# A change to a kernel

A Trainium2 kernel in raw Bass. Each change is traced through the code before it is run; then its result is given, and at the end why.

## The inputs

The reference program's inputs, by name, type and shape:

~~~text
L0_attn_x: float32 [2, 1024, 128]
L0_attn_Wq: float32 [128, 128]
L0_attn_Wk: float32 [128, 128]
L0_attn_Wv: float32 [128, 128]
L0_attn_Wbeta: float32 [128, 32]
L0_attn_bbeta: float32 [32]
L0_attn_Wo: float32 [128, 128]
L0_attn_bo: float32 [128]
L0_attn_ln_gamma: float32 [128]
L0_attn_ln_beta: float32 [128]
L0_ffn_router_w: float32 [8, 128]
L0_ffn_w1: float32 [8, 128, 512]
L0_ffn_w2: float32 [8, 512, 128]
L0_c: float32 [2, 128]
L0_wmod: float32 [128, 768]
~~~

## The kernel

This version passes the check below. Parts that the changes do not touch are left out, as marked.

~~~python
import numpy as np
import concourse.bass as bass
from concourse import mybir
from contextlib import ExitStack
F32 = mybir.dt.float32
BF16 = mybir.dt.bfloat16
U32 = mybir.dt.uint32
ALU = mybir.AluOpType
ACT = mybir.ActivationFunctionType
AX = mybir.AxisListType
P = 128
B, S, DM = 2, 1024, 128
H, DH, C = 16, 8, 2
HC = H * C
ROPE_HALF = DH // 2
# ... lines 16 to 22 left out
LOGIT_MAX = float(np.log(0.999 / 0.001))
TG = 4
GPB = S // (TG * P)
GROUPS = B * GPB
BLK = 32
BPT = P // BLK
SUB = 8
NSUB = BLK // SUB
# ... lines 31 to 38 left out
GT = TG * P
# ... lines 40 to 53 left out
           ("qbias", NSUB), ("later", P), ("hmask", HG), ("smask", SW), ("tri", P), ("spread", P), ("tile_half", TG * 2 * BPT), ("blk", BPT),
# ... lines 55 to 61 left out
WALL = 3 * DM + HC
# ... lines 63 to 103 left out
        self.sem, self.per, self.ahead = sem, per, per if ahead else 0
    def now(self, step, k=None):
        return step * self.per + (self.ahead + (self.per if k is None else k))
    def before(self, step, k=None):
# ... lines 108 to 111 left out
        self.g, self.step, self.lo, self.hi = g, step, lo, hi
# ... lines 113 to 116 left out
def program(nc, x_d, wall_d, wo_d, rows_d, rwt_d, w1_d, w2_d, ct_d, wmod_d, const_d, bo_d, out_d):
# ... lines 118 to 128 left out
    with ctx:
# ... lines 130 to 140 left out
        K = {n: const[:, s] for n, s in COL.items()}
# ... lines 142 to 146 left out
        ones_row = sb("ones_row", [1, P])
        vec_row = sb("vec_row", [1, ROWV])
        bias_row = sb("bias_row", [1, TG * HC])
        wall = sb("wall", [P, WALL])
        wo = sb("wo", [P, DM])
        rwt = sb("rwt", [P, NE])
        wmod = sb("wmod", [P, 6 * DM])
# ... lines 154 to 156 left out
        c_silu = sb("c_silu", [P, B])
        c_rep = sb("c_rep", [P, B, P])
        modc = sb("modc", [P, 4, GROUPS])
# ... lines 160 to 190 left out
        hT = sb("hT", [P, GT])
# ... lines 192 to 194 left out
        zl = sb("zl", [P, TG, HC])
        ze = sb("ze", [P, TG, HC])
        rate = sb("rate", [P, TG, HC])
        sums = sb("sums", [P, TG * 2, BPT])
        fk = sb("fk", [P, TG, HC, NSUB])
        ex = sb("ex", [P, 3 * TG * HC])
        dec = sb("dec", [P, 2, TG * 2 * BPT])
        fq = sb("fq", [P, TG * HC, NSUB])
# ... lines 203 to 271 left out
        last_id = sb("last_id", [NE, 1])
        last_b = sb("last_b", [NE, 1])
        last_idx = sb("last_idx", [NE, 2], U32)
# ... lines 275 to 280 stand in the diff
        T7 = ps[:, 7, :]
        O_ps = ps[:, 6, 0:H * E1]
        Z_ps = ps[:, 4, 0:TG * HC]
        T7_top = ps[:, 7, 256:512]
        U_ps = ps[:, 7, 0:2 * BPT * PW].rearrange("p (a j w) -> p a j w", a=2, w=PW)
        s_ident = sem("identity_in")
        s_const, s_wall, s_vec, s_c, s_wmod = sem("const_in"), sem("wall_in"), sem("vec_in"), sem("c_in"), sem("wmod_in")
# ... lines 288 to 295 left out
        s_modc, s_modc_sb = sem("modc_ps"), sem("modc_done")
# ... lines 297 to 300 left out
        s_trib = sem("tri_done")
# ... lines 302 to 306 left out
        dec_done = event("decays_kept", 1)
# ... lines 308 to 315 left out
        hT_done = event("hT_done", 1)
        proj = event("proj_ps", TG)
        logits = event("decay_logits_ps", 1)
        raw_done = event("raw_done", TG)
# ... lines 320 to 322 left out
        sum_ps = event("block_rates_ps", 1)
        sums_done = event("block_rates", 1)
        expo_ps = event("exponents_ps", 2)
        fk_done = event("fk_done", 1)
        ex_done = event("ex_done", 1, "act")
# ... lines 328 to 346 left out
        scored = event("heads_scored", TG, "pe")
# ... lines 348 to 352 left out
        att_ps = event("attention_ps", TG, "pe")
# ... lines 354 to 358 left out
        o_ps = event("wo_ps", 1, "pe")
# ... lines 360 to 364 left out
        h2_ps = event("h2_rows_ps", 1)
# ... lines 366 to 404 left out
        def whole(g):
            return Part(g, g, 0, TG, (T6, T7, T4, T7_top, T4))
        half_a = Part(GROUPS - 1, GROUPS - 1, 0, TG // 2, (T4, T5, T4, T4, T5))
        half_b = Part(GROUPS - 1, GROUPS, TG // 2, TG, (T6, T7, T6, T6, T7))
# ... lines 409 to 414 stand in the diff
            return ps[:, 6 + (u * CT + a) % 2, :]
        def rows_made(e, a):
            return a + 1 + (a > last_at(e))
        def output_gate(g):
            return gate_b[:].rearrange("p b g c -> p (b g) c")[:, g:g + 1, :].to_broadcast([P, TG, DM])
        def id_table(name, p):
            return K[name].rearrange("p (g t k) -> p g t k", g=GROUPS, k=TOPK)[:, p.g, p.lo:p.hi]
# ... lines 422 to 427 left out
        @block.sync
        def _(sp):
            sp.dma_start(X[:, 0].rearrange("p (t c) -> p t c", c=DM), x_v[0]).then_inc(s_x0, 16)
# ... lines 431 to 437 stand in the diff
            sp.dma_start(rwt[:], rwt_d).then_inc(s_small, 16)
            sp.dma_start(bo_col[:], bo_d).then_inc(s_bo, 16)
            sp.dma_start(X[:, 1:].rearrange("p g (t c) -> p (g t) c", c=DM),
# ... lines 441 to 489 left out
        def _(pool):
            g_ = nc.gpsimd
            g_.memset(one_neg[:], -1.0).then_inc(s_ms, 1)
            g_.memset(ones_row[:], 1.0).then_inc(s_ms, 1)
# ... lines 494 to 497 left out
            def dispatch(p, lo, hi):
                if lo == p.lo:
                    pool.wait_ge(s_filled, 16 * 18)
                    pool.wait_ge(row_done.sem, row_done.now(p.step))
                    pool.wait_ge(idx_done.sem, idx_done.now(p.step))
                    pool.wait_ge(wrow_done.sem, wrow_done.now(p.step))
                    pool.wait_ge(prow_done.sem, prow_done.now(p.step))
                apart(pool)
                for t in range(lo, hi):
                    for k in range(TOPK):
                        pool.indirect_dma_start(disp_d, bass.IndirectOffsetOnAxis(ap=idx[:, p.g, t, k:k + 1], axis=0),
                                                row[:, p.g, t, k, :], None, bounds_check=ROWS - 1, oob_is_err=False).then_inc(s_scat, 16)
            def group_table(v, g, tiles=TG):
                return v[:].rearrange("p b g c -> p (b g) c")[:, bass.ds(g, 1), :].to_broadcast([P, tiles, DM])
            def rows_of(v, g):
                return v[:, bass.ds(g, 1), :].rearrange("p g (t c) -> p (g t) c", c=DM)
            def residual_bias(g):
# ... lines 515 to 517 left out
                g_.tensor_tensor(x_, x_, group_table(attn_b, g), ALU.add).then_inc(xb_done.sem, 1)
            def keys_decayed(g):
                pool.wait_ge(phi_done.sem, phi_done.now(g))
                pool.wait_ge(ex_done.sem, ex_done.now(g))
                for t in range(TG):
                    f = ex[:, (2 * TG + t) * HC:(2 * TG + t + 1) * HC].rearrange("p (h c) -> p h c", c=C)
                    g_.tensor_tensor(ks[:, t], phi[:, t, H:2 * H, :].unsqueeze(2).to_broadcast([P, H, C, DH]),
                                     f.unsqueeze(3).to_broadcast([P, H, C, DH]), ALU.mult).then_inc(ks_done.sem, 1)
            pool.wait_ge(s_const, 16)
            keys_decayed(0)
            residual_bias(0)
            for g in range(GROUPS - 1):
                pool.wait_ge(u_ps.sem, u_ps.now(g))
# ... lines 531 to 540 stand in the diff
                for a in range(lo, hi):
                    pool.wait_ge(r_done[u].sem, r_done[u].now(i, rows_made(2 * i + u, a)))
                    apart(pool)
                    pool.indirect_dma_start(pair_d, bass.IndirectOffsetOnAxis(ap=meta[:, u, a, 0:1].bitcast(U32), axis=0),
# ... lines 545 to 555 left out
            last_rows_out(0)
            rows_out(1, NE // 2 - 1, 0, FA)
            last_rows_out(1)
            rows_out(1, NE // 2 - 1, FA, CT)
# ... lines 560 to 565 stand in the diff
                act.wait_ge(stats_a.sem, stats_a.now(hi - 2))
                a_.activation(log_ve[:, lo:hi], ve[:, lo:hi], ACT.Ln).then_inc(s_log, 1)
                act.wait_ge(s_log, n)
                a_.activation(rstd[:, lo:hi], log_ve[:, lo:hi], ACT.Exp, scale=-0.5).then_inc(s_rstd, 1)
            def inv_std(p, n):
                at = slice(p.lo, p.hi)
                act.wait_ge(stats_b.sem, stats_b.now(p.g, p.stats + (n + 1) * (2 * p.n + 1)))
                a_.activation(log_ve[:, 0, at], ve[:, 0, at], ACT.Ln).then_inc(log_done.sem, 1)
                act.wait_ge(log_done.sem, log_done.now(p.step, n + 1))
                a_.activation(rstd[:, 0, at], log_ve[:, 0, at], ACT.Exp, scale=-0.5).then_inc(rstd_done.sem, 1)
            act.wait_ge(s_cs, 1)
            a_.activation(c_e[:], c_s[:], ACT.Exp, scale=-1.0).then_inc(s_ce, 1)
# ... lines 578 to 580 left out
            def normalised(g):
                act.wait_ge(s_shift, min(g + 1, 3))
                at = bass.ds(g + 1, 1)
                for t in range(TG):
                    a_.activation(n1[:, t, :], rows_of(X, g)[:, t, :], ACT.Identity, bias=shift[:, at, t],
                                  scale=rstd[:, at, t]).then_inc(n1_done.sem, 1)
            def layer_input(g):
                act.wait_ge(n1T.sem, n1T.now(g))
                act.wait_ge(s_modc_sb, 3)
                if g:
                    act.wait_ge(keep_done.sem, keep_done.now(g - 1))
                a_.activation(hT[:], T5 if g else T4, ACT.Identity, bias=modc[:, 0, bass.ds(g, 1)], scale=modc[:, 1, bass.ds(g, 1)]).then_inc(hT_done.sem, 1)
            def projections(g):
                for t in range(TG):
                    act.wait_ge(proj.sem, proj.now(g, t + 1))
                    a_.copy(raw[:, t, :], proj_bank(g, t)[:, 0:3 * DM]).then_inc(raw_done.sem, 1)
            def softplus(g):
                act.wait_ge(zclamp.sem, zclamp.now(g))
                a_.activation(ze[:], zl[:], ACT.Exp, scale=-1.0).then_inc(zexp.sem, 1)
                act.wait_ge(zexp.sem, zexp.now(g))
                a_.activation(rate[:], ze[:], ACT.Ln, bias=1.0).then_inc(rate_done.sem, 1)
# ... lines 602 to 621 stand in the diff
            def query_factors_T(g):
                act.wait_ge(tfq.sem, tfq.now(g))
                for j in range(HG):
                    f = a_.mul(fqx[:, :, :, j, :].rearrange("p t b s -> p (t b) s"),
                               T5.rearrange("p (n s) -> p n s", s=BLK), K["hmask"][:, j:j + 1])
                f.then_inc(fqx_done.sem, 1)
            def keys_T(g, bank=T4):
                act.wait_ge(tk.sem, tk.now(g))
                a_.copy(kT[:], bank).then_inc(kT_done.sem, 1)
            def values(g):
                act.wait_ge(s_dms, 1)
                act.wait_ge(raw_done.sem, raw_done.now(g))
                if g >= 2:
                    act.wait_ge(att_ps.sem, att_ps.now(g - 2))
                a_.copy(v1[:, g % 2, :, :, 0:DH], raw[:, :, 2 * DM:3 * DM].rearrange("p t (h d) -> p t h d", d=DH)).then_inc(v1_done.sem, 1)
            def block_values(g, lo=0, hi=BPT):
                act.wait_ge(v1_done.sem, v1_done.now(g))
                for j in range(lo, hi):
                    a_.mul(vx[:, g % 2, :, j, :], v1[:, g % 2].rearrange("p t h e -> p t (h e)"), K["blk"][:, j:j + 1]).then_inc(vx_done.sem, 1)
            def queries_T(g):
                for a, bank in enumerate((T4, T5)):
                    act.wait_ge(tqi.sem, tqi.now(g, a + 1))
                    a_.copy(qiT[:, a, :], bank).then_inc(qiT_done.sem, 1)
            def copy_scores(g, t):
                act.wait_ge(scored.sem, scored.now(g, t + 1))
# ... lines 647 to 650 left out
                a_.copy(s_sb[:, t % 2], S_ps).then_inc(s_copied.sem, 1)
            def output_T(p):
                act.wait_ge(yT_ps.sem, yT_ps.now(p.step))
                a_.copy(yT[:, p.lo * P:p.hi * P], p.T_y[:, p.lo * P:p.hi * P]).then_inc(yT_done.sem, 1)
            def second_input(p):
                act.wait_ge(n2T.sem, n2T.now(p.step))
                at = bass.ds(p.g, 1)
                a_.activation(h2T[:, p.lo * P:p.hi * P], p.T_n[:, p.lo * P:p.hi * P], ACT.Identity, bias=modc[:, 2, at], scale=modc[:, 3, at]).then_inc(h2T_done.sem, 1)
            def pair_rows(p):
                act.wait_ge(h2_ps.sem, h2_ps.now(p.step))
                for k in range(TOPK):
                    a_.copy(row[:, p.g, p.lo:p.hi, k, 0:DM], p.T_h.rearrange("p (t c) -> p t c", c=DM)[:, p.lo:p.hi]).then_inc(row_done.sem, 1)
            def gap(p):
                act.wait_ge(dl_done.sem, dl_done.now(p.step))
                a_.activation(de[:, p.lo:p.hi], dl[:, p.lo:p.hi], ACT.Exp).then_inc(de_done.sem, 1)
            def kept_input(g):
                act.wait_ge(hT_done.sem, hT_done.now(g))
                if g == 0:
                    act.wait_ge(s_bo, 16)
                a_.activation(h_keep[:], hT[:], ACT.Identity, bias=bo_col[:], scale=1.0).then_inc(keep_done.sem, 1)
            def act_body(g, more):
# ... lines 672 to 681 left out
                if more:
                    key_factors(n)
                copy_scores(g, 3)
                if more:
                    query_factors_T(n)
                    keys_T(n)
                    block_values(n, 2, BPT)
                    if m < GROUPS:
                        normalised(m)
                    output_T(whole(g))
                    queries_T(n)
                    act.wait_ge(o_ps.sem, o_ps.now(g))
                    kept_input(n)
                    inv_std(whole(g), 0)
# ... lines 696 to 699 left out
                    inv_std(whole(g), 1)
                    if m < GROUPS:
                        softplus(m)
                    second_input(whole(g))
                    pair_rows(whole(g))
                    gap(whole(g))
                else:
                    output_T(half_a)
                    inv_std(half_a, 0)
                    inv_std(half_a, 1)
                    second_input(half_a)
                    output_T(half_b)
                    pair_rows(half_a)
                    gap(half_a)
                    inv_std(half_b, 0)
                    inv_std(half_b, 1)
                    second_input(half_b)
                    pair_rows(half_b)
                    gap(half_b)
# ... lines 719 to 735 stand in the diff
            queries_T(0)
            copy_scores(0, 1)
            normalised(1)
# ... lines 739 to 742 left out
            softplus(1)
# ... lines 744 to 747 left out
            for i in range(NE // 2):
                for u in range(2):
                    for k, (f, n) in enumerate(UPS):
# ... lines 751 to 755 left out
                        a_.activation(hid[:, u, f, c0:c0 + cn], ps[:, k % 4, 0:cn], ACT.Silu).then_inc(hid_done[u].sem, 1)
# ... lines 757 to 764 left out
        def _(dve):
# ... lines 766 to 777 left out
            def layernorm(src, at, done, first, lo=0, hi=TG, ready=None):
# ... lines 779 to 787 left out
                v_.tensor_scalar(ve[:, at, lo:hi], mv[:, at, lo:hi, 1], LN_EPS, None, ALU.add).then_inc(done, 1)
# ... lines 789 to 792 left out
                layernorm(rows_of(X, g), g + 1, stats_a.sem, g * (2 * TG + 1))
            def shifts(n, lo, hi):
                dve.wait_ge(s_rstd, n)
# ... lines 796 to 813 stand in the diff
                flat = lambda m: m[:].rearrange("p t h d -> p (t h) d")
                rv = rot[:].rearrange("p t h (r d) -> p (t h) r d", d=ROPE_HALF)
                v_.scalar_tensor_tensor(rv[:, :, 0, :], flat(m1), 1.0, flat(m2), ALU.add, ALU.subtract).then_inc(rot_done.sem, 1)
                v_.scalar_tensor_tensor(rv[:, :, 1, :], flat(m3), 1.0, flat(m4), ALU.add, ALU.add).then_inc(rot_done.sem, 1)
# ... lines 818 to 821 left out
            def decayed_queries(g):
                dve.wait_ge(phi_done.sem, phi_done.now(g))
                dve.wait_ge(ex_done.sem, ex_done.now(g))
                for t in range(TG):
                    f = ex[:, (TG + t) * HC:(TG + t + 1) * HC].rearrange("p (h c) -> p h c", c=C)
                    v_.tensor_tensor(qi[:, t], phi[:, t, 0:H, :].unsqueeze(2).to_broadcast([P, H, C, DH]),
                                     f.unsqueeze(3).to_broadcast([P, H, C, DH]), ALU.mult).then_inc(qi_done.sem, 1)
            def queries_T(g):
                dve.wait_ge(tq.sem, tq.now(g))
                for j in range(HG):
                    f = v_.tensor_scalar(qx[:, :, :, j, :].rearrange("p t b s -> p (t b) s"),
                                         T4.rearrange("p (n s) -> p n s", s=BLK), K["hmask"][:, j:j + 1], None, ALU.mult)
                f.then_inc(qx_done.sem, 1)
            def factors_T(g, bank=T5):
                dve.wait_ge(tfk.sem, tfk.now(g))
                v_.tensor_copy(fkT[:], bank).then_inc(fkT_done.sem, 1)
            def states(g, t, first=False):
                dve.wait_ge(u_ps.sem, u_ps.now(g, t + 1))
                for j in range(BPT):
                    n = BPT * t + j
                    for a in range(2):
                        if n:
                            dve.wait_ge(st_done.sem, st_done.now(g, made(n, a)))
                        elif first:
                            dve.wait_ge(s_state0, 1)
                            dve.wait_ge(dec_done.sem, dec_done.now(g))
                        else:
                            dve.wait_ge(carry_done.sem, carry_done.now(g - 1))
                            dve.wait_ge(dec_done.sem, dec_done.now(g))
                        if n == NB - 1 and a == 0:
                            dve.wait_ge(sbd_done.sem, sbd_done.now(g, 1))
                        at = (2 * t + a) * BPT + j
                        v_.scalar_tensor_tensor(state[:, (n + 1) % NB, a, :], state[:, n, a, :], dec[:, g % 2, at:at + 1],
                                                U_ps[:, a, j, :], ALU.mult, ALU.add).then_inc(st_done.sem, 1)
            def mask_states(g, t):
                dve.wait_ge(st_done.sem, st_done.now(g, made(BPT * t + BPT - 1, 1)))
                if t >= 2:
                    dve.wait_ge(att_ps.sem, att_ps.now(g, t - 1))
                else:
                    dve.wait_ge(att_ps.sem, att_ps.before(g, TG - 1 + t))
                pairs = [P, BPT * 2, SW // PW, PW]
                v_.tensor_tensor(sbd[:, t % 2].rearrange("p j a (h w) -> p (j a) h w", w=PW),
                                 state[:, BPT * t:BPT * (t + 1)].rearrange("p j a w -> p (j a) w").unsqueeze(2).to_broadcast(pairs),
                                 K["smask"].rearrange("p (h w) -> p h w", w=PW).unsqueeze(1).to_broadcast(pairs), ALU.mult).then_inc(sbd_done.sem, 1)
            def gated(g, t):
                dve.wait_ge(s_copied.sem, s_copied.now(g, t + 1))
                if t >= 2:
                    dve.wait_ge(att_ps.sem, att_ps.now(g, t - 1))
                else:
                    dve.wait_ge(att_ps.sem, att_ps.before(g, TG - 1 + t))
                v_.scalar_tensor_tensor(wts[:, t % 2].rearrange("p (a h) t -> p a (h t)", a=NHG), s_sb[:, t % 2], 0.0,
                                        D_ps, ALU.max, ALU.mult).then_inc(w_done.sem, 1)
            def normed(g, t):
                dve.wait_ge(att_ps.sem, att_ps.now(g, t + 1))
                ov_ = O_ps.rearrange("p (h e) -> p h e", e=E1)
                v_.tensor_scalar(den[:, t, :], ov_[:, :, DH], DEN_EPS, None, ALU.add).then_inc(den_done.sem, 1)
# ... lines 878 to 880 left out
                v_.tensor_tensor(y[:, t], ov_[:, :, 0:DH], rden[:, t, :].unsqueeze(2).to_broadcast([P, H, DH]), ALU.mult).then_inc(y_done.sem, 1)
            def own_norm(p):
                dve.wait_ge(o_ps.sem, o_ps.now(p.step))
# ... lines 884 to 889 left out
                for t in p.tiles:
                    dve.wait_ge(z3_done.sem, z3_done.now(p.g, t + 1))
                    x_ = rows_of(X, p.g)[:, t, :]
                    v_.scalar_tensor_tensor(x_, z3[:, t, :], rstd[:, 0, t:t + 1], x_, ALU.mult, ALU.add).then_inc(x2_done.sem, 1)
# ... lines 894 to 900 left out
            def choice(p):
# ... lines 902 to 916 left out
                v_.tensor_tensor(oh[:, at], K["iota"].unsqueeze(1).unsqueeze(1).to_broadcast([P, p.n, TOPK, NE]),
                                 ef[:, at].unsqueeze(3).to_broadcast([P, p.n, TOPK, NE]), ALU.is_equal).then_inc(choice_steps.sem, 1)
                dve.wait_ge(choice_steps.sem, choice_steps.now(p.step, 2))
                v_.tensor_tensor(msk[:, at], oh[:, at, 0, :], oh[:, at, 1, :], ALU.add).then_inc(choice_steps.sem, 1)
            def counted(p):
                dve.wait_ge(choice_steps.sem, choice_steps.now(p.step, 3))
                v_.tensor_reduce(group_count[:], msk[:, p.lo:p.hi].rearrange("p t e -> p e t"), AX.X, ALU.add).then_inc(count_done.sem, 1)
                dve.wait_ge(count_done.sem, count_done.now(p.step, 1))
                v_.tensor_tensor(pre[:, p.step + 1, :], pre[:, p.step, :], group_count[:], ALU.add).then_inc(count_done.sem, 1)
            def slot(p):
                at = slice(p.lo, p.hi)
                dve.wait_ge(rk_ps.sem, rk_ps.now(p.step))
                rkv = p.T_l[:, 64:64 + TG * NE].rearrange("p (t e) -> p t e", e=NE)
                v_.tensor_tensor(rm[:, at], oh[:, at], rkv[:, at].unsqueeze(2).to_broadcast([P, p.n, TOPK, NE]), ALU.mult).then_inc(slot_steps.sem, 1)
                dve.wait_ge(slot_steps.sem, slot_steps.now(p.step, 1))
                v_.tensor_reduce(rk[:, at], rm[:, at], AX.X, ALU.add).then_inc(slot_steps.sem, 1)
                dve.wait_ge(slot_steps.sem, slot_steps.now(p.step, 2))
                v_.tensor_scalar(ov[:, at], rk[:, at], float(CAP), 1e6, ALU.is_ge, ALU.mult).then_inc(slot_steps.sem, 1)
                v_.scalar_tensor_tensor(sl[:, at], ef[:, at], float(CAP), rk[:, at], ALU.mult, ALU.add).then_inc(slot_steps.sem, 1)
                dve.wait_ge(slot_steps.sem, slot_steps.now(p.step, 4))
                v_.tensor_tensor(idx[:, p.g, at], sl[:, at], ov[:, at], ALU.add).then_inc(idx_done.sem, 1)
            def weights(p):
                at = slice(p.lo, p.hi)
                dve.wait_ge(de_done.sem, de_done.now(p.step))
                v_.tensor_scalar(dp[:, at], de[:, at], 1.0, None, ALU.add).then_inc(slot_steps.sem, 1)
# ... lines 942 to 948 left out
                v_.tensor_tensor(row[:, p.g, at, :, DM:DM + 1].bitcast(U32).rearrange("p t k o -> p t (k o)"), shifted[:, at],
                                 id_table("pid", p), ALU.add).then_inc(prow_done.sem, 1)
            def residual(g):
# ... lines 952 to 957 left out
                v_.tensor_tensor(x_, x_, gh[:], ALU.add).then_inc(s_resid, 1)
                dve.wait_ge(s_resid, g + 1)
            def gate_tables():
# ... lines 961 to 967 left out
                for n in range(2):
                    v_.scalar_tensor_tensor(gates[:, :, n, :], gsign[:, :, n, :], -1.0, gabs[:, :, n, :], ALU.add, ALU.mult).then_inc(s_gate, 1)
                dve.wait_ge(s_gate, 7)
                dve.wait_ge(s_vecs, 1)
                def per_group(v):
                    return v.unsqueeze(2).to_broadcast([P, B, GPB, DM])
                for out_, j in ((attn_g, 1), (attn_b, 2)):
                    v_.tensor_tensor(out_[:], per_group(gates[:, :, 0, :]),
                                     vecs[:, j * DM:(j + 1) * DM].unsqueeze(1).unsqueeze(1).to_broadcast([P, B, GPB, DM]), ALU.mult).then_inc(s_tables, 1)
                v_.tensor_copy(gate_b[:], per_group(gates[:, :, 1, :])).then_inc(s_tables, 1)
                dve.wait_ge(s_tables, 3)
            def dve_body(g, more):
# ... lines 980 to 997 left out
                if more:
# ... lines 999 to 1003 left out
                    v_.tensor_scalar(state[:, 0], state[:, 0], K["keep"][:, bass.ds(n, 1)], None, ALU.mult).then_inc(carry_done.sem, 1)
                    normed(g, 3)
                    own_norm(whole(g))
                    gated(n, 0)
                    states(n, 0)
                    second_statistics(whole(g))
                    mask_states(n, 0)
                    gated(n, 1)
                    if m < GROUPS:
                        clipped_logits(m)
                    states(n, 1)
                    second_norm(whole(g))
                    mask_states(n, 1)
                    choice(whole(g))
                    slot(whole(g))
                    weights(whole(g))
                    counted(whole(g))
                else:
                    own_norm(half_a)
                    normed(g, 2)
                    second_statistics(half_a)
                    second_norm(half_a)
                    normed(g, 3)
# ... lines 1027 to 1034 stand in the diff
                    slot(half_b)
                    weights(half_b)
            statistics(0)
            dve.wait_ge(s_c, 16)
            v_.tensor_scalar(c_s[:], cT[:], -80.0, None, ALU.max).then_inc(s_cs, 1)
            dve.wait_ge(s_ce, 1)
            v_.tensor_scalar(c_s[:], c_e[:], 1.0, None, ALU.add).then_inc(s_cs, 1)
# ... lines 1042 to 1044 left out
            v_.tensor_tensor(c_silu[:], cT[:], c_e[:], ALU.mult).then_inc(s_csilu, 1)
            shifts(1, 1, 2)
            dve.wait_ge(s_vec, 16)
            v_.tensor_copy(bias_row[:].rearrange("o (t h) -> o t h", t=TG),
# ... lines 1049 to 1063 stand in the diff
            v_.tensor_copy(ident_b[:], ident).then_inc(s_trib, 1)
# ... lines 1065 to 1071 stand in the diff
            v_.tensor_copy(mod_b[:].rearrange("p b n c -> p (b n c)"), ps[:, 2, :]).then_inc(s_gate, 2)
            queries_T(0)
            factors_T(0, T7)
            decayed_queries(0)
# ... lines 1076 to 1084 left out
            clipped_logits(1)
# ... lines 1086 to 1089 left out
            def last_slots():
                v_.memset(lastT[:, NE:NE + 1], 0.0).then_inc(s_lastT_sb, 1)
                dve.wait_ge(s_lastT, 1)
                v_.tensor_copy(lastT[:, 0:NE], T6[:, 0:NE]).then_inc(s_lastT_sb, 1)
                dve.wait_ge(s_lastT_sb, 2)
            def slots_T(u, i, e):
                dve.wait_ge(bT_ps[u].sem, bT_ps[u].now(i))
                dve.wait_ge(up_ps[u].sem, up_ps[u].before(i))
                v_.tensor_copy(bT[:, u, 1:513], T4).then_inc(bT_done[u].sem, 1)
                v_.tensor_copy(bT[:, u, 513:CAP], T5[:, 0:P]).then_inc(bT_done[u].sem, 1)
# ... lines 1100 to 1106 left out
            def last_indices():
# ... lines 1108 to 1110 left out
                for n in range(2):
                    v_.tensor_tensor(last_idx[:, n:n + 1], last_id[:], K["skip_last"][0:NE, n:n + 1], ALU.add).then_inc(s_prep, 1)
                v_.tensor_scalar(last_b[:], last_id[:], float(PAIRS + NTOK // B), None, ALU.is_ge).then_inc(s_prep, 1)
# ... lines 1114 to 1116 left out
                v_.scalar_tensor_tensor(last_gate[0:NE], gate_d[0:NE], last_b[:], gate_b[0:NE, 0, 0, :], ALU.mult, ALU.add).then_inc(s_prep, 1)
            def row_gates():
# ... lines 1119 to 1121 left out
                v_.tensor_scalar(second[:], row_id[:], float(PAIRS + NTOK // B), None, ALU.is_ge).then_inc(s_rowgate, 1)
                dve.wait_ge(s_rowgate, 2)
                for a in range(CT):
                    v_.scalar_tensor_tensor(row_gate[:, a, :], gate_d, second[:, a:a + 1], gate_b[:, 0, 0, :], ALU.mult, ALU.add).then_inc(s_rowgate, 1)
# ... lines 1126 to 1137 left out
            def last_products(u, i):
# ... lines 1139 to 1141 left out
                for f in range(1, FT):
                    dve.wait_ge(last_done[u].sem, last_done[u].now(i, f))
                    v_.scalar_tensor_tensor(last_p[:, u], w2t[:, u, f, :], hid[:, u, f, 0:1], last_p[:, u], ALU.mult, ALU.add).then_inc(last_done[u].sem, 1)
# ... lines 1145 to 1173 left out
            v_.tensor_scalar(lastR[:, 0, :], T4[0:NE, 0:P], lastx[:, DM + 1:RW], None, ALU.mult).then_inc(s_lastR, 1)
# ... lines 1175 to 1180 left out
            v_.scalar_tensor_tensor(lastR[:, 1, :], T5[0:NE, 0:P], lastx[:, DM + 1:RW], last_gate[0:NE], ALU.mult, ALU.mult).then_inc(s_lastR, 1)
            gated_rows_of_last(i, FA, CT)
            for g in range(GROUPS):
                dve.wait_ge(s_yb[g], 16)
                v_.tensor_tensor(ys[:, g], yb[:, g, :, 0, :], yb[:, g, :, 1, :], ALU.add).then_inc(s_ys, 1)
# ... lines 1186 to 1188 left out
                v_.tensor_tensor(ys[:, g].rearrange("p t c -> p (t c)"), ys[:, g].rearrange("p t c -> p (t c)"), X[:, g], ALU.add).then_inc(s_ys, 1)
            for g in range(GROUPS):
                dve.wait_ge(s_ys, 3 * g + 3)
                dve.wait_ge(s_yt[g], 16)
                v_.tensor_tensor(yo[:, g], ys[:, g], yt[:, g], ALU.add).then_inc(s_yo, 1)
        @block.tensor
        def _(pe):
            mm = nc.tensor.matmul
            start_ahead(pe, "pe")
            pe.wait_ge(s_vec, 16)
            pe.wait_ge(s_ms, 4)
# ... lines 1200 to 1208 stand in the diff
                return nc.tensor.transpose(out, in_, ident[0:in_.shape[0], 0:in_.shape[0]])
            def keep_streaming(bank, n):
                for _ in range(n):
                    mm(bank.rearrange("p (n c) -> p n c", c=P), ident_b[:], later_b[:].unsqueeze(1).to_broadcast([P, 4, P]), start=True, stop=True)
            def norm_T(g):
                for t in range(TG):
                    pe.wait_ge(n1_done.sem, n1_done.now(g, t + 1))
# ... lines 1216 to 1256 stand in the diff
                for t in range(TG):
                    f = tr(T5[:, t * P:(t + 1) * P], fqv[:, t, :])
                f.then_inc(tfq.sem, 1)
            def key_T(g, banks=(T4, T5)):
                if banks[0] is T4:
                    pe.wait_ge(qx_done.sem, qx_done.now(g))
                for t in range(TG):
                    f = tr(banks[0][:, t * P:(t + 1) * P], phi[:, t, H:2 * H, :].rearrange("p h d -> p (h d)"))
# ... lines 1265 to 1270 stand in the diff
            def decayed_query_T(g):
                pe.wait_ge(qi_done.sem, qi_done.now(g))
                pe.wait_ge(kT_done.sem, kT_done.now(g))
                pe.wait_ge(fkT_done.sem, fkT_done.now(g))
                for a in range(2):
                    for t in range(TG):
                        f = tr(ps[:, 4 + a, t * P:(t + 1) * P], qi[:, t, a * HALF:(a + 1) * HALF].rearrange("p h c d -> p (h c d)"))
                    f.then_inc(tqi.sem, 1)
            def attention(g, t):
# ... lines 1280 to 1282 left out
                for h in range(H):
                    for j in range(BPT):
                        r = slice(j * BLK, (j + 1) * BLK)
                        mm(O_ps[r, h * E1:(h + 1) * E1], wts[r, t % 2, h, :], v1[r, g % 2, t, h, :], start=(h == 0), stop=False,
                           skip_group_check=True, tile_position=(j * BLK, j * BLK))
# ... lines 1288 to 1290 left out
                for j in range(BPT):
                    for a in range(2):
                        f = mm(O_ps[j * BLK:(j + 1) * BLK, a * SW:(a + 1) * SW], qiT[:, a, t * P + j * BLK:t * P + (j + 1) * BLK],
                               sbd[:, t % 2, j, a, :], start=False, stop=True, skip_group_check=True, tile_position=(0, j * BLK))
                f.then_inc(att_ps.sem, 1)
            def adds(g, t, first=False):
                if t:
                    pe.wait_ge(st_done.sem, st_done.now(g, 2 * t * BPT))
# ... lines 1299 to 1305 left out
                for a in range(2):
                    for c in range(HALF // HP):
                        h = a * HALF + c * HP
                        f = mm(U_ps[c * 32:(c + 1) * 32, a, :, :], ks[:, t, h:h + HP].rearrange("p h c d -> p (h c d)"),
                               vx[:, g % 2, t, :, h * E1:h * E1 + PW], start=True, stop=True, tile_position=(0, c * 32))
                f.then_inc(u_ps.sem, 1)
            def scores(g, t):
                pe.wait_ge(w_done.sem, w_done.now(g, t) if t else w_done.before(g))
                apart(pe)
                def head_groups(w, j, st, mv_, **kw):
                    at = w * P
                    for hg in range(NHG):
                        r = slice(hg * 32, hg * 32 + 32)
                        f = mm(ps[j * BLK:(j + 1) * BLK, hg, at:at + P], st(r), mv_(r),
                               skip_group_check=True, tile_position=(hg * 32, j * BLK), **kw)
                    return f
                for hg in range(NHG):
                    mm(ps[:, hg, 0:P], ident_b[:], later_b[:], start=True, stop=False, skip_group_check=True)
# ... lines 1324 to 1329 left out
                f.then_inc(scored.sem, 1)
# ... lines 1331 to 1345 left out
            def out_project(p):
                pe.wait_ge(yT_done.sem, yT_done.now(p.step))
                for t in p.tiles:
                    f = mm(p.T_o[:, t * P:(t + 1) * P], yT[:, t * P:(t + 1) * P], wo[:], start=False, stop=True,
                           skip_group_check=True)
                f.then_inc(o_ps.sem, 1)
# ... lines 1352 to 1356 left out
            def route(p):
# ... lines 1358 to 1363 left out
                f.then_inc(h2_ps.sem, 1)
            def ranks(p):
# ... lines 1366 to 1374 left out
                mm(at(p.lo).rearrange("p (t e) -> p t e", e=NE), ones_b[:],
                   pre[:, p.step:p.step + 1, :].to_broadcast([P, p.n, NE]), start=False, stop=True, skip_group_check=True).then_inc(rk_ps.sem, 1)
            def pe_body(g, more):
# ... lines 1378 to 1387 left out
                if more:
# ... lines 1389 to 1392 left out
                    input_back(whole(g))
                    output_T(whole(g))
                    decayed_query_T(n)
                    out_project(whole(g))
# ... lines 1397 to 1400 left out
                    keep_streaming(T6, 3)
                    adds(n, 0)
                    keep_streaming(T6, 3)
# ... lines 1404 to 1411 left out
                    keep_streaming(T4, 2)
                    second_T(whole(g))
                    if m < GROUPS:
                        project(m, 0, 1)
                    pe.wait_ge(w_done.sem, w_done.now(n, 2))
                    keep_streaming(ps[:, 0, :], 2)
                    route(whole(g))
                    if m == GROUPS:
                        keep_streaming(ps[:, 0, :], 3)
                    ranks(whole(g))
                else:
                    pe.wait_ge(row_done.sem, row_done.before(g))
                    input_back(half_a)
                    output_T(half_a)
                    pe.wait_ge(y_done.sem, y_done.now(g, 2))
                    keep_streaming(T6, 5)
                    out_project(half_a)
                    attention(g, 2)
                    pe.wait_ge(w_done.sem, w_done.now(g))
                    keep_streaming(ps[:, 0, :], 4)
                    attention(g, 3)
                    second_T(half_a)
                    input_back(half_b)
                    output_T(half_b)
                    route(half_a)
                    out_project(half_b)
                    ranks(half_a)
                    keep_streaming(ps[:, 0, :], 12)
                    second_T(half_b)
                    keep_streaming(ps[:, 0, :], 3)
                    route(half_b)
                    keep_streaming(ps[:, 0, :], 5)
# ... lines 1444 to 1465 stand in the diff
            pe.wait_ge(fqx_done.sem, fqx_done.now(0))
            pe.wait_ge(kT_done.sem, kT_done.now(0))
            pe.wait_ge(fkT_done.sem, fkT_done.now(0))
# ... lines 1469 to 1474 left out
            keep_streaming(T4, 8)
# ... lines 1476 to 1478 left out
            project(1, 0, 1)
# ... lines 1480 to 1482 left out
            def slots_T(u, i):
# ... lines 1484 to 1488 left out
                for a in range(CT):
                    f = tr(ps[:, 4 + a // 4, (a % 4) * P:(a % 4 + 1) * P], xb[:, u, a, 0:DM])
                f.then_inc(bT_ps[u].sem, 1)
            def up(u, i, lo, hi):
# ... lines 1493 to 1495 left out
                for k in range(lo, hi):
# ... lines 1497 to 1500 left out
                    elif u:
# ... lines 1502 to 1504 left out
                    mm(ps[:, k % 4, 0:cn], w1t[:, u, f * P:(f + 1) * P], bT[:, u, c0:c0 + cn], start=True, stop=True).then_inc(up_ps[u].sem, 1)
# ... lines 1506 to 1533 left out
            tr(T6[:, 0:NE], lastx[:, 0:DM]).then_inc(s_lastT, 1)
# ... lines 1535 to 1544 left out
            tr(T4[0:NE, 0:P], lastO[:]).then_inc(s_lastO, 1)
# ... lines 1546 to 1549 left out
            tr(T5[0:NE, 0:P], lastO[:]).then_inc(s_lastO, 1)
# ... lines 1551 to 1577 left out
~~~

## The check

Each version is built for the chip and then run in the instruction-level simulator with its race detector on. The run must end, and the outputs must be finite and agree with the reference within bounds. A version can fail by a data race, a semaphore race, a deadlock, NaN or inf, wrong values, a read of memory that it has not written, or a refusal by the build. The simulator fills memory that was never written with NaN and refuses most reads of bytes that still belong to an earlier tile. The race detector takes semaphore waits and drains, with what follows from them, as order. Queue order serves between TensorE's matmuls and transposes, except in the row-tile case below; on another engine it does not order a compute instruction's write after an earlier compute instruction's read, whatever the distance. It also counts as data races, when nothing orders them, two engines on one PSUM bank and 32-partition quadrant, reads included; two matmuls from different row tiles of one tiling mode into one bank and quadrant; and two Pool instructions in which different Q7 cores both read or both write the same 16 partitions, the cores being counted from each operand's start partition. A wait on an engine's compute instruction covers its earlier compute instructions. Most reads of SBUF or PSUM bytes last written under another tensor's name are refused, padding included.

## Change 1, to the kernel above

~~~diff
--- before.py
+++ after.py
@@ -275,6 +275,7 @@
         ps = ctx.enter_context(nc.psum_tensor("ps", [P, 8, 512], F32))
         S_ps = ps[:, 0:NHG, 0:P]
         D_ps = ps[:, 0:NHG, P:2 * P]
+        T0 = ps[:, 0, :]
         T4 = ps[:, 4, :]
         T5 = ps[:, 5, :]
         T6 = ps[:, 6, :]
@@ -409,6 +410,10 @@
         def rope_table(name, g, lo, hi):
             v = K[name].rearrange("p (g t d) -> p g t d", g=GROUPS, t=TG)[:, g, lo:hi, :]
             return v.unsqueeze(2).to_broadcast([P, hi - lo, 2 * H, ROPE_HALF])
+        def logit_bank(g):
+            return Z_ps if g else T6[:, 0:TG * HC]
+        def decay_banks(g):
+            return (T4, T5) if g else (ps[:, 1, :], T0)
         def proj_bank(g, t):
             return ps[:, 5 - t % 2 if g else 4 + t % 2, :]
         def row_bank(u, a):
@@ -431,7 +436,6 @@
             sp.dma_start(cT[:], ct_d).then_inc(s_c, 16)
             sp.dma_start(const[:, 0:P], const_d[:, 0:P]).then_inc(s_ident, 16)
             sp.dma_start(vec_row[:], rows_d).then_inc(s_vec, 16)
-            sp.dma_start(wmod[:], wmod_d).then_inc(s_wmod, 16)
             sp.dma_start(wall[:], wall_d).then_inc(s_wall, 16)
             sp.dma_start(const[:, P:NCONST], const_d[:, P:NCONST]).then_inc(s_const, 16)
             sp.dma_start(wo[:], wo_d).then_inc(s_small, 16)
@@ -531,10 +535,22 @@
                 keys_decayed(g + 1)
                 residual_bias(g + 1)
                 if g:
+                    pool.wait_ge(att_ps.sem, att_ps.now(g))
+                    dispatch(whole(g - 1), 0, 1)
+                    pool.wait_ge(o_ps.sem, o_ps.now(g))
+                    dispatch(whole(g - 1), 1, 2)
                     pool.wait_ge(att_ps.sem, att_ps.now(g + 1, 1))
-                    dispatch(whole(g - 1), 0, TG)
-            pool.wait_ge(att_ps.sem, att_ps.now(GROUPS - 1))
-            dispatch(whole(GROUPS - 2), 0, TG)
+                    dispatch(whole(g - 1), 2, 3)
+                    pool.wait_ge(h2_ps.sem, h2_ps.now(g))
+                    dispatch(whole(g - 1), 3, TG)
+            last = GROUPS - 1
+            dispatch(whole(last - 1), 0, 1)
+            pool.wait_ge(scored.sem, scored.now(last, 3))
+            dispatch(whole(last - 1), 1, 2)
+            pool.wait_ge(att_ps.sem, att_ps.now(last, 2))
+            dispatch(whole(last - 1), 2, 3)
+            pool.wait_ge(scored.sem, scored.now(last, 4))
+            dispatch(whole(last - 1), 3, TG)
             dispatch(half_a, half_a.lo, half_a.hi)
             dispatch(half_b, half_b.lo, half_b.hi)
             def rows_out(u, i, lo, hi):
@@ -560,6 +576,7 @@
         @block.scalar
         def _(act):
             a_ = nc.scalar
+            act.dma_start(wmod[:], wmod_d).then_inc(s_wmod, 16)
             act.preload_act_table_set("natural_log_exp_and_others")
             start_ahead(act, "act")
             def input_inv_std(n, lo, hi):
@@ -602,20 +619,21 @@
             def query_factors(g):
                 act.wait_ge(expo_ps.sem, expo_ps.now(g))
                 for i in range(NSUB):
-                    f = a_.activation(fq[:, :, i], T4[:, 0:TG * HC], ACT.Exp, bias=K["qbias"][:, i:i + 1], scale=-1.0)
+                    f = a_.activation(fq[:, :, i], decay_banks(g)[0][:, 0:TG * HC], ACT.Exp, bias=K["qbias"][:, i:i + 1], scale=-1.0)
                 f.then_inc(fq_done.sem, 1)
             def key_factors(g):
                 act.wait_ge(expo_ps.sem, expo_ps.now(g))
                 for i in range(NSUB):
-                    f = a_.activation(fk[:].rearrange("p t h i -> p (t h) i")[:, :, i], T5[:, i * TG * HC:(i + 1) * TG * HC],
+                    f = a_.activation(fk[:].rearrange("p t h i -> p (t h) i")[:, :, i], decay_banks(g)[1][:, i * TG * HC:(i + 1) * TG * HC],
                                       ACT.Exp, bias=K["kbias"][:, i:i + 1])
                 f.then_inc(fk_done.sem, 1)
             def block_factors(g):
                 act.wait_ge(expo_ps.sem, expo_ps.now(g))
-                a_.activation(ex[:, TG * HC:3 * TG * HC], T4[:, TG * HC:3 * TG * HC], ACT.Exp, scale=-1.0).then_inc(ex_done.sem, 1)
+                bank = decay_banks(g)[0]
+                a_.activation(ex[:, TG * HC:3 * TG * HC], bank[:, TG * HC:3 * TG * HC], ACT.Exp, scale=-1.0).then_inc(ex_done.sem, 1)
                 if g >= 2:
                     act.wait_ge(st_done.sem, st_done.now(g - 2))
-                a_.activation(dec[:, g % 2], T4[:, 3 * TG * HC:3 * TG * HC + TG * 2 * BPT], ACT.Exp, scale=-1.0).then_inc(dec_done.sem, 1)
+                a_.activation(dec[:, g % 2], bank[:, 3 * TG * HC:3 * TG * HC + TG * 2 * BPT], ACT.Exp, scale=-1.0).then_inc(dec_done.sem, 1)
             def feature_exp(g):
                 act.wait_ge(rot_done.sem, rot_done.now(g))
                 a_.activation(rexp[:], rot[:], ACT.Exp, bias=one_neg[:]).then_inc(rexp_done.sem, 1)
@@ -719,17 +737,17 @@
             normalised(0)
             act.wait_ge(s_ms, 4)
             layer_input(0)
-            softplus(0)
             projections(0)
             act.wait_ge(s_const, 16)
             values(0)
+            softplus(0)
             block_values(0, 0, 1)
             feature_exp(0)
+            key_factors(0)
             query_factors(0)
-            key_factors(0)
             block_factors(0)
+            keys_T(0, T6)
             query_factors_T(0)
-            keys_T(0, T6)
             block_values(0, 1, BPT)
             input_inv_std(2, 2, 3)
             copy_scores(0, 0)
@@ -796,18 +814,18 @@
                 v_.scalar_tensor_tensor(shift[:, lo:hi], mv[:, lo:hi, :, 0], -1.0, rstd[:, lo:hi], ALU.mult, ALU.mult).then_inc(s_shift, 1)
             def clipped_logits(g):
                 dve.wait_ge(logits.sem, logits.now(g))
-                v_.tensor_scalar(zl[:].rearrange("p t h -> p (t h)"), Z_ps if g else T5[:, 0:TG * HC], -LOGIT_MAX, LOGIT_MAX,
+                v_.tensor_scalar(zl[:].rearrange("p t h -> p (t h)"), logit_bank(g), -LOGIT_MAX, LOGIT_MAX,
                                  ALU.max, ALU.min).then_inc(zclamp.sem, 1)
             def rope_products(g, lo=0, hi=TG):
                 dve.wait_ge(raw_done.sem, raw_done.now(g, hi))
                 uv = raw[:, lo:hi, 0:2 * DM].rearrange("p t (h r d) -> p t h r d", r=2, d=ROPE_HALF)
                 for n, (m_, r, name) in enumerate(((m1, 0, "cos"), (m2, 1, "sin"), (m3, 0, "sin"), (m4, 1, "cos"))):
                     v_.tensor_tensor(m_[:, lo:hi], uv[:, :, :, r, :], rope_table(name, g, lo, hi), ALU.mult).then_inc(rope_a.sem, hi - lo)
-                    if n == 3 and hi == TG:
+                    if n == 3 and hi == TG and g:
                         block_rates(g)
             def block_rates(g):
                 dve.wait_ge(sum_ps.sem, sum_ps.now(g))
-                v_.tensor_tensor(sums[:], T4[:, 448:448 + BPT].unsqueeze(1).to_broadcast([P, TG * 2, BPT]),
+                v_.tensor_tensor(sums[:], decay_banks(g)[0][:, 448:448 + BPT].unsqueeze(1).to_broadcast([P, TG * 2, BPT]),
                                  K["tile_half"].rearrange("p (a b) -> p a b", b=BPT), ALU.mult).then_inc(sums_done.sem, 1)
             def rotated(g):
                 dve.wait_ge(rope_a.sem, rope_a.now(g))
@@ -1027,8 +1045,8 @@
                     choice(half_a)
                     own_norm(half_b)
                     second_statistics(half_b)
+                    slot(half_a)
                     second_norm(half_b)
-                    slot(half_a)
                     counted(half_a)
                     weights(half_a)
                     choice(half_b)
@@ -1049,15 +1067,18 @@
                            vec_row[:, 3 * DM:ROWV].unsqueeze(1).to_broadcast([1, TG, HC])).then_inc(s_biasrow, 1)
             dve.wait_ge(s_vecp, 1)
             v_.tensor_copy(vecs[:], ps[:, 1, 0:ROWV]).then_inc(s_vecs, 1)
-            dve.wait_ge(s_modc, 1)
-            mc = ps[:, 0, 0:4 * B].rearrange("p (j b) -> p j b", b=B)
-            for b in range(B):
-                v_.tensor_copy(modc[:, :, b * GPB:(b + 1) * GPB], mc[:, :, b:b + 1].to_broadcast([P, 4, GPB])).then_inc(s_modc_sb, 1)
-            dve.wait_ge(s_modc_sb, 2)
-            v_.tensor_scalar(modc[:, 1:4:2, :], modc[:, 1:4:2, :], 1.0, None, ALU.add).then_inc(s_modc_sb, 1)
+            def modulation(n, bank):
+                j = 2 * n
+                mc = ps[:, bank, 0:2 * B].rearrange("p (j b) -> p j b", b=B)
+                dve.wait_ge(s_modc, n + 1)
+                for b in range(B):
+                    v_.tensor_copy(modc[:, j:j + 2, b * GPB:(b + 1) * GPB], mc[:, :, b:b + 1].to_broadcast([P, 2, GPB])).then_inc(s_modc_sb, 1)
+                dve.wait_ge(s_modc_sb, 3 * n + 2)
+                v_.tensor_scalar(modc[:, j + 1:j + 2, :], modc[:, j + 1:j + 2, :], 1.0, None, ALU.add).then_inc(s_modc_sb, 1)
+            modulation(0, 0)
             dve.wait_ge(s_csilu, 1)
             v_.tensor_copy(c_rep[:], c_silu[:].unsqueeze(2).to_broadcast([P, B, P])).then_inc(s_crep, 1)
-            clipped_logits(0)
+            modulation(1, 3)
             dve.wait_ge(s_const, 16)
             v_.tensor_copy(tri_b[:], K["tri"]).then_inc(s_trib, 1)
             v_.tensor_copy(later_b[:], K["later"]).then_inc(s_trib, 1)
@@ -1065,7 +1086,9 @@
             dve.wait_ge(s_trib, 3)
             rope_products(0, 0, TG // 2)
             rope_products(0, TG // 2, TG)
+            clipped_logits(0)
             rotated(0)
+            block_rates(0)
             statistics(1)
             features(0)
             dve.wait_ge(s_modb, 1)
@@ -1200,9 +1223,11 @@
             mm(ps[:, 1, 0:ROWV], ones_row[:], vec_row[:], start=True, stop=True).then_inc(s_vecp, 1)
             pe.wait_ge(s_wmod, 16)
             pe.wait_ge(s_csilu, 1)
-            for n, j in enumerate((0, 1, 3, 4)):
-                f = mm(ps[:, 0, n * B:(n + 1) * B], wmod[:, j * DM:(j + 1) * DM], c_silu[:], start=True, stop=True)
-            f.then_inc(s_modc, 1)
+            def modulation(bank, js):
+                for n, j in js:
+                    f = mm(ps[:, bank, n * B:(n + 1) * B], wmod[:, j * DM:(j + 1) * DM], c_silu[:], start=True, stop=True)
+                f.then_inc(s_modc, 1)
+            modulation(0, ((0, 0), (1, 1)))
             pe.wait_ge(s_ident, 16)
             pe.wait_ge(s_wall, 16)
             def tr(out, in_, **kw):
@@ -1216,41 +1241,48 @@
                     f = tr((T5 if g else T4)[:, t * P:(t + 1) * P], n1[:, t, :])
                 f.then_inc(n1T.sem, 1)
             def logit_bias(g):
-                mm(Z_ps if g else T5[:, 0:TG * HC], ones_row[:], bias_row[:], start=True, stop=False, skip_group_check=True)
+                mm(logit_bank(g), ones_row[:], bias_row[:], start=True, stop=False, skip_group_check=True)
             def decay_logits(g):
                 pe.wait_ge(hT_done.sem, hT_done.now(g))
                 for t in range(TG):
-                    f = mm((Z_ps if g else T5)[:, t * HC:(t + 1) * HC], hT[:, t * P:(t + 1) * P], wall[:, 3 * DM:WALL], start=False, stop=True,
+                    f = mm(logit_bank(g)[:, t * HC:(t + 1) * HC], hT[:, t * P:(t + 1) * P], wall[:, 3 * DM:WALL], start=False, stop=True,
                            skip_group_check=True)
                 f.then_inc(logits.sem, 1)
             def project(g, lo, hi):
+                pe.wait_ge(hT_done.sem, hT_done.now(g))
                 for t in range(lo, hi):
                     if t >= 2:
                         pe.wait_ge(raw_done.sem, raw_done.now(g, t - 1))
-                    elif t and g < 2:
+                    elif t and g == 1:
                         pe.wait_ge(zclamp.sem, zclamp.now(g))
                     elif t and g >= 2:
                         pe.wait_ge(row_done.sem, row_done.now(g - 2))
                     mm(proj_bank(g, t)[:, 0:3 * DM], hT[:, t * P:(t + 1) * P], wall[:, 0:3 * DM], start=True, stop=True).then_inc(proj.sem, 1)
             def exponents(g):
-                pe.wait_ge(raw_done.sem, raw_done.now(g))
+                if g:
+                    pe.wait_ge(raw_done.sem, raw_done.now(g))
                 pe.wait_ge(rate_done.sem, rate_done.now(g))
                 rv = rate[:].rearrange("p t h -> p (t h)")
-                mm(T4[:, 448:448 + BPT], rv, K["blk"], start=True, stop=True).then_inc(sum_ps.sem, 1)
+                across, within = decay_banks(g)
+                mm(across[:, 448:448 + BPT], rv, K["blk"], start=True, stop=True).then_inc(sum_ps.sem, 1)
                 for i in range(NSUB):
-                    f = mm(T5[:, i * TG * HC:(i + 1) * TG * HC], K["gk"][:, i * P:(i + 1) * P], rv, start=True, stop=True)
+                    f = mm(within[:, i * TG * HC:(i + 1) * TG * HC], K["gk"][:, i * P:(i + 1) * P], rv, start=True, stop=True)
                 f.then_inc(expo_ps.sem, 1)
                 pe.wait_ge(sums_done.sem, sums_done.now(g))
                 for i, n in enumerate(("own", "cq", "ck")):
-                    mm(T4[:, i * TG * HC:(i + 1) * TG * HC], K[n], rv, start=True, stop=True)
-                mm(T4[:, 3 * TG * HC:3 * TG * HC + TG * 2 * BPT], K["spread"], sums[:].rearrange("p a b -> p (a b)"),
+                    mm(across[:, i * TG * HC:(i + 1) * TG * HC], K[n], rv, start=True, stop=True)
+                mm(across[:, 3 * TG * HC:3 * TG * HC + TG * 2 * BPT], K["spread"], sums[:].rearrange("p a b -> p (a b)"),
                    start=True, stop=True).then_inc(expo_ps.sem, 1)
             def query_T(g):
                 pe.wait_ge(phi_done.sem, phi_done.now(g))
-                pe.wait_ge(dec_done.sem, dec_done.now(g))
+                if g:
+                    pe.wait_ge(dec_done.sem, dec_done.now(g))
                 for t in range(TG):
                     f = tr(T4[:, t * P:(t + 1) * P], phi[:, t, 0:H, :].rearrange("p h d -> p (h d)"))
                 f.then_inc(tq.sem, 1)
+                if g:
+                    query_factors_T(g)
+            def query_factors_T(g):
                 pe.wait_ge(fk_done.sem, fk_done.now(g))
                 pe.wait_ge(fq_done.sem, fq_done.now(g))
                 fqv = fq[:].rearrange("p (t h) i -> p t (h i)", t=TG)
@@ -1265,6 +1297,8 @@
                 f.then_inc(tk.sem, 1)
                 if banks[1] is T5:
                     pe.wait_ge(fqx_done.sem, fqx_done.now(g))
+                else:
+                    pe.wait_ge(fk_done.sem, fk_done.now(g))
                 for t in range(TG):
                     f = tr(banks[1][:, t * P:(t + 1) * P], fk[:, t].rearrange("p h i -> p (h i)"))
                 f.then_inc(tfk.sem, 1)
@@ -1444,22 +1478,24 @@
                     ranks(half_b)
                     keep_streaming(ps[:, 0, :], 34)
             norm_T(0)
+            modulation(3, ((0, 3), (1, 4)))
+            project(0, 0, TG)
             pe.wait_ge(s_biasrow, 1)
             logit_bias(0)
             decay_logits(0)
-            project(0, 0, TG)
-            pe.wait_ge(s_const, 16)
-            pe.wait_ge(s_trib, 3)
-            exponents(0)
             pe.wait_ge(s_crep, 1)
             for b in range(B):
                 for n, j in enumerate((2, 5)):
                     f = mm(ps[:, 2, (2 * b + n) * DM:(2 * b + n + 1) * DM], c_rep[:, b, :], wmod[:, j * DM:(j + 1) * DM], start=True, stop=True)
             f.then_inc(s_modb, 1)
+            pe.wait_ge(s_const, 16)
+            pe.wait_ge(s_trib, 3)
+            exponents(0)
             pe.wait_ge(s_small, 32)
-            keep_streaming(ps[:, 3, :], 8)
+            keep_streaming(ps[:, 3, :], 2)
             query_T(0)
             key_T(0, (T6, T7))
+            query_factors_T(0)
             pe.wait_ge(s_gate, 2)
             keep_streaming(ps[:, 3, :], 5)
             pe.wait_ge(qx_done.sem, qx_done.now(0))
~~~

### Trace

1. Hunks in order.
- Names: `T0` (bank 0), `logit_bank(g)` (group 0: `T6`, 128 columns), `decay_banks(g)` (group 0: bank 1 and `T0`; otherwise `T4`, `T5`).
- `wmod` load moves from the sync queue to the scalar queue, same `s_wmod`.
- Pool: `dispatch` is split into single tiles, with new waits on `o_ps`, `h2_ps`, `scored`, `att_ps`.
- ScalarE: factor reads use `decay_banks`; in the prologue `softplus(0)` follows `values(0)`, `key_factors(0)` precedes `query_factors(0)`, and `keys_T(0, T6)` precedes `query_factors_T(0)`.
- VectorE: `clipped_logits` and `block_rates` banks; group 0's `block_rates` moves after `rotated(0)`; `slot(half_a)` precedes `second_norm(half_b)`; `modulation` is split in two (banks 0 and 3); `clipped_logits(0)` moves after the rope products.
- PE: split modulation; `project(0)` before the logits; `s_modb` matmuls before `exponents(0)`; `query_factors_T` split out; several waits become conditional.

2. `wmod`. `act.dma_start(wmod[:], wmod_d).then_inc(s_wmod, 16)` is first in the ScalarE stream, with no wait ahead of it. PE waits `s_wmod, 16`. The Trainium skill's DMA page makes the full 16 the landing signal, and one DMA feeds this semaphore. DMA from ACT is legal.

3. Modulation counts. PE raises `s_modc` to 1 (bank 0, j=0,1) and to 2 (bank 3, j=3,4). VectorE's first call waits 1, copies twice (`s_modc_sb` 2), waits 3*0+2=2, and adds (3). The second waits `s_modc` 2, makes 4 and 5, waits 5, makes 6. `layer_input` waits 3, exactly when rows 0 and 1 of `modc` are ready. Could `second_input` read rows 2 and 3 too early? It waits `n2T`, which follows VectorE's `second_norm`, far behind `modulation(1, 3)` on the same engine; a wait on a later instruction covers it.

4. Cycle in that prologue? VectorE's second call needs PE's `modulation(3, ...)`, after `norm_T(0)`. That needs `n1_done`, made by `normalised(0)` on `s_shift` 1, from `shifts(1, 1, 2)` earlier on VectorE. PE's `project` then needs `hT_done`, which needs `s_modc_sb` 3, from the first call. No loop.

5. `project(0, 0, TG)` uses banks 4, 5, 4, 5. Bank 4 held `n1` transposes, read by `layer_input(0)`; the new `pe.wait_ge(hT_done.sem, ...)` orders that. At t=1, bank 5 has no earlier occupant in the printed prologue, since logits moved to `T6`. At t=2 the wait is `raw_done` 1, at t=3 it is 2. For group 1, t=1 is bank 4, where `Z_ps` lies, and `zclamp` is still waited on. ScalarE runs `projections(0)` before `softplus(0)`, so it cannot block on logits that follow the projections.

6. `values(0)` now precedes `softplus(0)`. It waits `s_dms`, whose increment is left out. In the old order `features(0)` needed `rexp` from after `values(0)`, so the increment came before then. The printed VectorE stretch from old `clipped_logits(0)` to `features(0)` shows no such memset; the helper bodies are partly hidden. Nothing shown makes a cycle.

7. Logits: `logit_bias(0)` starts at `T6[:, 0:128]`, then four accumulating 32-column matmuls add to it. No other start falls between them in bank 6. `clipped_logits(0)` reads `T6`; meanwhile PE writes bank 2. Before `key_T(0, (T6, T7))` overwrites `T6`, `exponents(0)` has waited `rate_done`, which follows `zclamp`. Ordered.

8. `exponents(0)` drops its `raw_done` wait and writes banks 1 and 0. Earlier readers are the VectorE `vecs` copy (bank 1) and `modulation(0, 0)` (bank 0). PE waits `s_trib, 3` first, raised by VectorE after both. `sum_ps` writes bank 1 columns 448–451; PE then writes bank 0 while VectorE reads bank 1; PE returns to bank 1 only after `sums_done`. Columns end at 384+32=416, so the ranges are disjoint. `expo_ps` counts two, and each ScalarE reader waits for both.

9. Does VectorE deadlock at `block_rates(0)` before `features(0)`? It needs `sum_ps`, which needs `rate_done`: ScalarE `softplus(0)` after `clipped_logits(0)`, already issued on VectorE. PE ahead of it needs `s_crep`, `s_const`, `s_trib`, all earlier. ScalarE `feature_exp(0)` needs `rot_done`, before `block_rates(0)`. That chain runs.

10. Group 0's `query_T` loses `dec_done`. `T4` was last read by `projections(0)`; the rope products wait `raw_done` for all four tiles before anything rotated reaches `phi`. The decays no longer occupy `T4`, so the removed wait has no bank to protect. `key_T` gains `fk_done` before transposing `fk` into `T7`. `query_factors_T(0)` waits `fk_done` and `fq_done` before `T5`, whose projection contents are covered by the same `raw_done` chain.

11. ScalarE then waits `tk` before `tfq`; PE issues `tk`, `tfk`, `tfq` in that order. VectorE's `factors_T(0, T7)` follows `queries_T(0)`. `decayed_query_T(0)` rewrites banks 4 and 5 after the waits on `qx_done` and `fqx_done`.

12. Banks 0 and 1 are reused by `scores(0, 0)`. Are ScalarE's late reads (`block_factors(0)`) finished? PE waits `fqx_done.now(0)` first, and `query_factors_T(0)` follows `block_factors(0)` on ScalarE. Yes. Bank 3: `keep_streaming(ps[:, 3, :], 2)` follows `s_trib`, after `modulation(1, 3)`. Bank 2 is protected by `s_gate, 2` before scores.

13. Single-buffered `rate`, `fk`, `fq`: ScalarE has waited on full `expo_ps(0)` before `softplus(1)`. Later `key_factors(1)` waits on PE's exponents of group 1, behind the transposes of group 0.

14. Pool trips. GROUPS=4, so g=0 sends nothing; g=1 sends group 0 as tiles 0, 1, 2, 3; g=2 sends group 1; the tail sends group 2. The first piece has `lo == p.lo`, so the row, index and weight waits are taken; later pieces inherit them. The `s_scat` total is unchanged. Could `h2_ps.now(g)` hold up `keys_decayed(g + 2)` fatally? `h2_ps(g)` comes from `route(whole(g))` in PE body g; the next trip already needs all of `u_ps(g + 1)`, whose last tiles belong to body g+1. The new wait asks nothing later. `o_ps(g)` is earlier still. In the tail, `scored(last, 3)`, `att_ps(last, 2)` and `scored(last, 4)` need no Pool work issued after them in the printed lines. Lines 528–530 are left out.

15. `slot(half_a)` ahead of `second_norm(half_b)` needs `ranks(half_a)`. PE issues that before `second_T(half_b)`, the consumer of that norm. `out_project(half_b)` needs `yT`, independent of the moved norm. `half_a` uses banks 4 and 5, `half_b` 6 and 7. `slot_steps` keeps its printed order. Some `ranks` waits are hidden.

16. Weighing: no printed line gives an unordered access, a cycle or an early read. The riskiest new access is the decay exponents in banks 0 and 1, closed on entry by `s_trib, 3` and on exit by `fqx_done.now(0)`. Residual risk is in hidden waits around Pool and `ranks`. The forecast is a pass.

Verdict before the run: it passes the check (chance of passing: 82 in 100).

### Result

The version passed the check. It also gave the right result on a Trainium2 chip.

## Why change 1 passed

A near version failed with a data race:

~~~text
PsumBankConflict: PSUM bank conflict (core 0): PE WRITE(ps) and the earlier DVE READ(ps) both use PSUM bank 0, partitions 0-31, and nothing orders them: the earlier instruction is DVE instruction #25 and engine PE is only synchronized with DVE instructions through #21.
Prior Instruction I-1171 : DVE TensorCopy out=[dt.float32@modc_set+2:[[16, 128], [4, 2], [1, 2]]] in=[dt.float32@ps_set+1:[[4096, 128], [2, 2], [0, 2]]]  update:S[modc_done]++1
[cut]
~~~

From that version to this one:

~~~diff
--- before.py
+++ after.py
@@ -1068,16 +1068,16 @@
             dve.wait_ge(s_vecp, 1)
             v_.tensor_copy(vecs[:], ps[:, 1, 0:ROWV]).then_inc(s_vecs, 1)
-            mc = ps[:, 0, 0:4 * B].rearrange("p (j b) -> p j b", b=B)
-            def modulation(n):
+            def modulation(n, bank):
                 j = 2 * n
+                mc = ps[:, bank, 0:2 * B].rearrange("p (j b) -> p j b", b=B)
                 dve.wait_ge(s_modc, n + 1)
                 for b in range(B):
-                    v_.tensor_copy(modc[:, j:j + 2, b * GPB:(b + 1) * GPB], mc[:, j:j + 2, b:b + 1].to_broadcast([P, 2, GPB])).then_inc(s_modc_sb, 1)
+                    v_.tensor_copy(modc[:, j:j + 2, b * GPB:(b + 1) * GPB], mc[:, :, b:b + 1].to_broadcast([P, 2, GPB])).then_inc(s_modc_sb, 1)
                 dve.wait_ge(s_modc_sb, 3 * n + 2)
                 v_.tensor_scalar(modc[:, j + 1:j + 2, :], modc[:, j + 1:j + 2, :], 1.0, None, ALU.add).then_inc(s_modc_sb, 1)
-            modulation(0)
+            modulation(0, 0)
             dve.wait_ge(s_csilu, 1)
             v_.tensor_copy(c_rep[:], c_silu[:].unsqueeze(2).to_broadcast([P, B, P])).then_inc(s_crep, 1)
-            modulation(1)
+            modulation(1, 3)
             dve.wait_ge(s_const, 16)
             v_.tensor_copy(tri_b[:], K["tri"]).then_inc(s_trib, 1)
@@ -1224,9 +1224,9 @@
             pe.wait_ge(s_wmod, 16)
             pe.wait_ge(s_csilu, 1)
-            def modulation(js):
+            def modulation(bank, js):
                 for n, j in js:
-                    f = mm(ps[:, 0, n * B:(n + 1) * B], wmod[:, j * DM:(j + 1) * DM], c_silu[:], start=True, stop=True)
+                    f = mm(ps[:, bank, n * B:(n + 1) * B], wmod[:, j * DM:(j + 1) * DM], c_silu[:], start=True, stop=True)
                 f.then_inc(s_modc, 1)
-            modulation(((0, 0), (1, 1)))
+            modulation(0, ((0, 0), (1, 1)))
             pe.wait_ge(s_ident, 16)
             pe.wait_ge(s_wall, 16)
@@ -1479,5 +1479,5 @@
                     keep_streaming(ps[:, 0, :], 34)
             norm_T(0)
-            modulation(((2, 3), (3, 4)))
+            modulation(3, ((0, 3), (1, 4)))
             project(0, 0, TG)
             pe.wait_ge(s_biasrow, 1)
~~~

Splitting the modulation makes PE write a second pair of products (four columns) while VectorE may still be reading the first pair. Between PE's two groups stand the load waits `s_ident` and `s_wall`, which do not depend on VectorE, and `norm_T(0)`, which waits only on `n1_done`. That leads back to `s_shift`, raised by `shifts(1, 1, 2)`, earlier on VectorE than `modulation(0, 0)`. So nothing orders PE's second group after the copies of the first.

The lines that keep this right are `modulation(3, ((0, 3), (1, 4)))` on PE and `modulation(1, 3)` on VectorE: the second pair goes to bank 3.

The near version sent both pairs to bank 0. Its message names VectorE's read at `ps_set+1` into `modc_set+2`, the b=1 copy of the first call, with PE ordered only through VectorE #21 and the read at #25. The PE write's instruction is cut, but it must be the second group's: PE's next write to bank 0, in `exponents(0)`, waits for `s_trib`, raised after that read. Different columns do not help: the rule, from the message and the check, and in the Trainium skill's PSUM page, is by bank and 32-partition quadrant.

Later reuse is closed too. Bank 0 is next written in `exponents(0)` and bank 3 in `keep_streaming(ps[:, 3, :], 2)`, both after `pe.wait_ge(s_trib, 3)`, raised after both VectorE calls. In the kernel before the change, one group wrote all four products before one signal.

The trace in hindsight. The forecast was right, but the deciding hazard was never put as a question. Step 3 recounts the semaphores and step 12 closes the exit from bank 3. No step says that PE's second group runs without order after VectorE's first reads, so that bank 3 is what separates them.

Step 14 is false in "Lines 528–530 are left out": they are printed, `residual_bias(0)`, `for g in range(GROUPS - 1):` and the `u_ps` wait.

Step 16 is false in "The riskiest new access is the decay exponents": the near run shows it is the second modulation.

Steps 6 and 15 rested partly on hidden lines (`s_dms`, `ranks`), as did step 3 on `second_T`; the pass settles those doubts for the simulator, and the chip gave the right result.

To carry over. When one group of matmuls is split into two with separate signals, check whether the second write is ordered after the reads of the first half; if not, it needs a wait or another PSUM bank or quadrant, since disjoint columns in the same bank and quadrant still conflict.
